# A change to a kernel

A Trainium2 kernel in raw Bass. Each change is traced through the code before it is run; then its result is given, and at the end why.

## The inputs

The reference program's inputs, by name, type and shape:

~~~text
x: float32 [6250, 256]
src: int32 [206250]
dst: int32 [206250]
edge_type_8: int32 [206250]
L0_gnn_weights: float32 [3, 8, 256, 256]
L0_gnn_roots: float32 [3, 256, 256]
L0_gnn_biases: float32 [3, 256]
L0_mix_ln1_g: float32 [256]
L0_mix_ln1_b: float32 [256]
L0_mix_Wx: float32 [256, 256]
L0_mix_bx: float32 [256]
L0_mix_Wq: float32 [32, 4]
L0_mix_Wk: float32 [32, 4]
L0_mix_Wv: float32 [32, 32]
L0_mix_Wo: float32 [256, 256]
L0_mix_bo: float32 [256]
L0_mix_ln2_g: float32 [256]
L0_mix_ln2_b: float32 [256]
L0_mix_W1: float32 [256, 1024]
L0_mix_b1: float32 [1024]
L0_mix_W2: float32 [1024, 256]
L0_mix_b2: float32 [256]
L0_ffn_router_w: float32 [8, 256]
L0_ffn_w1: float32 [8, 256, 256]
L0_ffn_b1: float32 [8, 256]
L0_ffn_w2: float32 [8, 256, 256]
L0_ffn_b2: float32 [8, 256]
~~~

## The kernel

This version passes the check below. Parts that the changes do not touch are left out, as marked.

~~~python
import numpy as np
import concourse.bass as bass
from concourse import mybir
from concourse.alu_op_type import AluOpType as ALU
from contextlib import ExitStack
FP32 = mybir.dt.float32
I32 = mybir.dt.int32
U32 = mybir.dt.uint32
ACT = mybir.ActivationFunctionType
AX = mybir.AxisListType
EPS = 1e-5
WIN = 125
WIN_A = 112
TILE = 128
TILES = 4
RING = 8
STATIC = 7
# ... lines 18 to 23 stand in the diff
    R = t["L0_gnn_weights"].shape[1]
    ROWS = R + 1
    K = D // 128
    NW = nodes // WIN
    assert nodes % WIN == 0 and NW % 2 == 0 and NW % LN1 == 0
    body_edges = TILE * TILES * RING
    BODIES = -(-edges // body_edges)
    CHUNKS = BODIES * RING
    UNITS = CHUNKS
    FILLED = -(-edges // (TILE * TILES))
    LAST_CHUNKS = FILLED - (BODIES - 1) * RING
    NT = CHUNKS * TILES
    TB = -(-NT // 128)
    full_tiles = edges // TILE
    rest = edges - full_tiles * TILE
    full_blocks = full_tiles // 128
    last_rows = full_tiles - full_blocks * 128
    H, DH = 8, 32
    KR = t["L0_mix_Wq"].shape[1]
    HK = H * KR
    FF = t["L0_mix_W1"].shape[1]
# ... lines 45 to 50 stand in the diff
    table_nodes = [a.rearrange("(n r) d -> n (r d)", r=R) for a in table]
# ... lines 52 to 57 stand in the diff
            return ctx.enter_context(nc.sbuf_tensor(name, shape, dt))
        def sem(name):
            return ctx.enter_context(nc.semaphore(name))
        ident = sb("ident", [128, 128])
        iota_win = sb("iota_win", [128, 2 * WIN])
        win_base = sb("win_base", [128, NW])
        neg_half = sb("neg_half", [WIN, 1])
        zero_col = sb("zero_col", [128, 1])
        act_warm = sb("act_warm", [128, 1])
        ones_row = sb("ones_row", [HK, WIN])
        head_mask = sb("head_mask", [HK, D])
        iota_e = sb("iota_e", [WIN, E])
# ... lines 70 to 75 stand in the diff
        bias_bc = sb("bias_bc", [WIN, 3, D])
        y_stage = [sb(f"y_stage{i}", [WIN, ROWS * D]) for i in range(2)]
        x_in = [sb(f"x_in{i}", [WIN, D]) for i in range(2)]
        xn_rows = [sb(f"xn_in{i}", [128, D]) for i in range(2)]
        xn_in = [a[0:WIN, :] for a in xn_rows]
        base_in = [sb(f"base_in{i}", [WIN, D]) for i in range(2)]
        hT_rows = [sb(f"hT{i}", [128, K, 128]) for i in range(2)]
        hT = [a[:, :, 0:WIN] for a in hT_rows]
        h_sum = sb("h_sum", [WIN, D])
        xhat = sb("xhat", [WIN, D])
        xhatT = sb("xhatT", [128, K, WIN])
        xnT = sb("xnT", [128, K, WIN])
        x_bufs = [*x_in, *base_in]
        stats = sb("stats", [WIN, 6])
        mv = sb("mv", [WIN, 2])
        stats0 = sb("stats0", [WIN, 6])
        mv0 = [sb(f"mv0_{i}", [WIN, 2]) for i in range(2)]
        rstd = [sb(f"rstd{i}", [WIN, 1]) for i in range(2)]
        ln1_mv = sb("ln1_mv", [WIN, NW, 2])
        ln1_scale = sb("ln1_scale", [WIN, NW])
        ln1_shift = sb("ln1_shift", [WIN, NW])
        Wx = sb("Wx", [128, K, D])
        Wo = sb("Wo", [128, K, D])
        Wqkv = sb("Wqkv", [128, BDW])
        NV = 5 * K + FJ + 2 * E * K
        vectors = sb("vectors", [128, NV])
        cols = vectors[:, 0:5 * K].rearrange("p (i k) -> p i k", k=K)
        b1_col = vectors[:, 5 * K:5 * K + FJ]
        b1e = vectors[:, 5 * K + FJ:5 * K + FJ + E * K].rearrange("p (e k) -> p e k", k=K)
        rwT = vectors[:, 5 * K + FJ + E * K:NV].rearrange("p (e k) -> p k e", k=K)
        mix_bc = sb("mix_bc", [WIN, 2, D])
        qk_all = sb("qk_all", [WIN, NW * K, 2 * QK])
        kexp = sb("kexp", [WIN, NW, HK])
# ... lines 109 to 111 left out
        big = sb("big", [128, big_cols])
# ... lines 113 to 150 left out
        LAST, MORE, PASSES, FREES = 0, NW, 2 * NW, 2 * NW + 1
        bounds = sb("bounds", [1, 2 * NW + 2], I32)
        bounds_f = sb("bounds_f", [NW, 8])
        bounds_row = qk_all[0:1, :, :].rearrange("p a b -> p (a b)")[:, 0:7 * NB_INTS].rearrange("p (i n) -> p i n", i=7)
        PREP = TB * 128
        prep_i = big[:, 0:PREP].bitcast(I32)
        prep_f = big[:, PREP:2 * PREP]
        prep_d = big[:, 2 * PREP:3 * PREP].bitcast(I32)
        prep_df = big[:, 3 * PREP:4 * PREP]
        prep_t = big[:, 4 * PREP:5 * PREP].bitcast(I32)
        assert 5 * PREP <= big_cols
        SP_ = max(n for n in range(1, 129) if edges % n == 0)
        ordC = edges // SP_
        assert 3 * ordC <= RING * TILES * D
        order_a = ring[:, 0:ordC].bitcast(I32)
        order_b = ring[:, ordC:2 * ordC].bitcast(I32)
        order_c = ring[:, 2 * ordC:3 * ordC]
# ... lines 168 to 170 left out
        assert 5 * PREP + UNITS <= big_cols
# ... lines 172 to 185 left out
        edges_loaded = sem("edges_loaded")
        prep_chain = sem("prep_chain")
        prep_ready = sem("prep_ready")
        firsts_spread = sem("firsts_spread")
        prep_tr = sem("prep_tr")
        prep_ev = sem("prep_ev")
        bounds_tr = sem("bounds_tr")
        bounds_done = sem("bounds_done")
        W_loaded = sem("W_loaded")
        W0_loaded = [sem(f"W0_loaded{b}") for b in range(4)]
        gnn_bias_loaded = sem("gnn_bias_loaded")
        mix_loaded = sem("mix_loaded")
        moe_loaded = sem("moe_loaded")
        ff_loaded = sem("ff_loaded")
        x0_loaded = [sem(f"x0_loaded{i}") for i in range(4)]
        x_loaded = [sem(f"x_loaded{i}") for i in range(2)]
        xn_loaded = [sem(f"xn_loaded{i}") for i in range(2)]
        base_loaded = [sem(f"base_loaded{i}") for i in range(2)]
        var_ready = sem("var_ready")
        rstd_ready = sem("rstd_ready")
        router_chain = sem("router_chain")
        b2_taken = sem("b2_taken")
        dve_chain = sem("dve_chain")
        xn_ready = sem("xn_ready")
        ln1_ready = sem("ln1_ready")
        ln1_vars = sem("ln1_vars")
        ln1_scaled = sem("ln1_scaled")
        xn_stored = [sem(f"xn_stored{i}") for i in range(2)]
        tr_done = sem("tr_done")
        hT_ready = sem("hT_ready")
        y_done = sem("y_done")
        y_evac_act = sem("y_evac_act")
        y_evac_dve = sem("y_evac_dve")
# ... lines 219 to 224 stand in the diff
        more_ready = [sem(f"more_ready{i}") for i in range(2)]
        more_used = [sem(f"more_used{i}") for i in range(2)]
        nodes_moved = sem("nodes_moved")
        summed = sem("summed")
        xhat_ready = sem("xhat_ready")
        mixT_done = sem("mixT_done")
        xhatT_ready = sem("xhatT_ready")
        xnT_ready = sem("xnT_ready")
        xm_done = sem("xm_done")
        xmT_ready = sem("xmT_ready")
        qkv_done = sem("qkv_done")
        qk_copied = sem("qk_copied")
        v_copied = sem("v_copied")
        mid_dve = sem("mid_dve")
        mid_ops = sem("mid_ops")
        mid_act = sem("mid_act")
        mid_pe = sem("mid_pe")
        q_ready = sem("q_ready")
        qT_done = sem("qT_done")
        qT_ready = sem("qT_ready")
        attn_done = sem("attn_done")
        ff_done = sem("ff_done")
        gelu_done = sem("gelu_done")
        ffo_done = sem("ffo_done")
        res_ready = sem("res_ready")
        res_stored = sem("res_stored")
        tanh_ready = sem("tanh_ready")
        t_ready = sem("t_ready")
        logits_done = sem("logits_done")
        lmax_ready = sem("lmax_ready")
        rexp_ready = sem("rexp_ready")
        comb_ready = sem("comb_ready")
        combT_done = sem("combT_done")
# ... lines 258 to 273 left out
        def apart(eng):
            eng.sem_inc(waits_apart, 1)
        def stored_before(phase, turn, parity=0):
            whole = 32 if phase == 0 else 48
            earlier = (32 + 48 * (phase - 1)) * (NW // 2) if phase else 0
            return earlier + turn * whole + (4 * 16 * phase if parity else 0)
        S_CHAIN, P2_CHAIN, P3_CHAIN, R_CHAIN = 3, 15, 13, 9
        block = ctx.enter_context(nc.Block())
        def read_int(eng, at, top):
            ap = bounds[0:1, bass.ds(at, 1)] if not isinstance(at, int) else bounds[0:1, at:at + 1]
            return eng.value_load(ap, min_val=0, max_val=top)
        PREP_AT, ROWS_AT = 6, 7
# ... lines 286 to 304 left out
        def _(sp):
            for i in range(1, 4):
                sp.dma_start(x_bufs[i][:, :], t["x"][i * WIN:(i + 1) * WIN, :]).then_inc(x0_loaded[i], 16)
            sp.wait_ge(x0_loaded[3], 16)
            for b in range(4):
                sp.wait_ge(W0_loaded[b], 16 * K)
            sp.wait_ge(prep_zeroed, 1)
            for name, dst in (("src", prep_i), ("edge_type_8", prep_t), ("dst", prep_d)):
                a = t[name]
                v = dst[:, 0:TB * 128].rearrange("p (b f) -> p b f", f=128)
                if full_blocks:
                    sp.dma_start(v[:, 0:full_blocks, :], a[0:full_blocks * 128 * TILE]
                                 .rearrange("(b p f) -> p b f", p=128, f=TILE)).then_inc(edges_loaded, 16)
                sp.dma_start(v[0:last_rows, full_blocks, :],
                             a[full_blocks * 128 * TILE:full_tiles * TILE]
                             .rearrange("(p f) -> p f", f=TILE)).then_inc(edges_loaded, 16)
                sp.dma_start(v[last_rows:last_rows + 1, full_blocks, 0:rest],
                             a[full_tiles * TILE:edges].rearrange("(p f) -> p f", p=1)).then_inc(edges_loaded, 16)
            a = t["dst"]
            sp.dma_start(order_a[0:SP_, :], a.rearrange("(p f) -> p f", p=SP_)).then_inc(edges_loaded, 16)
            sp.dma_start(order_b[0:SP_ - 1, :], a[1:1 + (SP_ - 1) * ordC]
                         .rearrange("(p f) -> p f", p=SP_ - 1)).then_inc(edges_loaded, 16)
            sp.dma_start(order_b[SP_ - 1:SP_, 0:ordC - 1], a[1 + (SP_ - 1) * ordC:edges]
                         .rearrange("(p f) -> p f", p=1)).then_inc(edges_loaded, 16)
            for l in range(3):
                sp.dma_start(bias_bc[:, l, :], t["L0_gnn_biases"][l:l + 1, :].broadcast_to([WIN, D])
                              ).then_inc(gnn_bias_loaded, 16)
            sp.wait_ge(consts_made, 5)
            n_mix = 0
            def mix(dst, src):
                nonlocal n_mix
                n_mix += 1
                sp.dma_start(dst, src).then_inc(mix_loaded, 16)
            mix(root0, t["L0_gnn_roots"][0].rearrange("(k p) e -> p k e", p=128))
            mix(Wx[:, :, :], t["L0_mix_Wx"].rearrange("(k p) e -> p k e", p=128))
            mix(Wo[:, :, :], t["L0_mix_Wo"].rearrange("(k p) e -> p k e", p=128))
            for i, name in enumerate(("ln1_g", "ln1_b", "bx", "ln2_g", "ln2_b")):
                mix(vector_rows[i * K:(i + 1) * K, :], t["L0_mix_" + name].rearrange("(k p) -> k p", p=128))
            at = 5 * K + FJ
            mix(vector_rows[5 * K:at, :], t["L0_mix_b1"].rearrange("(j p) -> j p", p=128))
            mix(vector_rows[at:at + E * K, :], t["L0_ffn_b1"].rearrange("e (k p) -> (e k) p", p=128))
            mix(vector_rows[at + E * K:NV, :], t["L0_ffn_router_w"].rearrange("e (k p) -> (e k) p", p=128))
            mix(mix_bc[:, 0, :], t["L0_mix_bo"].unsqueeze(0).broadcast_to([WIN, D]))
            mix(mix_bc[:, 1, :], t["L0_mix_b2"].unsqueeze(0).broadcast_to([WIN, D]))
            for j in range(4):
                mix(Wqkv[j * DH:(j + 1) * DH, j * KR:(j + 1) * KR], t["L0_mix_Wq"])
                mix(Wqkv[j * DH:(j + 1) * DH, QK + j * KR:QK + (j + 1) * KR], t["L0_mix_Wk"])
# ... lines 352 to 372 stand in the diff
            nc.gpsimd.memset(prep_i[:, lo:TB * 128], 0)
            nc.gpsimd.memset(prep_t[:, lo:TB * 128], 0)
            nc.gpsimd.memset(order_b[:, ordC - 1:ordC], PADDED)
            nc.gpsimd.memset(prep_d[:, lo:TB * 128], PADDED).then_inc(prep_zeroed, 1)
            nc.gpsimd.memset(ident[:], 1.0).then_inc(consts_made, 1)
            pool.wait_ge(consts_made, 1)
            nc.gpsimd.affine_select(out=ident[:], in_=ident[:], compare_op=ALU.is_equal, fill=0.0,
                                    base=0, pattern=[[-1, 128]], channel_multiplier=1).then_inc(consts_made, 1)
            nc.gpsimd.iota(iota_win[:, :], pattern=[[1, 2 * WIN]], base=0, channel_multiplier=0,
                           allow_small_or_imprecise_dtypes=True)
            nc.gpsimd.iota(win_base[:, :], pattern=[[WIN, NW]], base=0, channel_multiplier=0,
                           allow_small_or_imprecise_dtypes=True)
            nc.gpsimd.iota(iota_e[:, :], pattern=[[1, E]], base=0, channel_multiplier=0,
                           allow_small_or_imprecise_dtypes=True)
            nc.gpsimd.iota(thresholds[:, :], pattern=[[0, 1]], base=WIN, channel_multiplier=WIN,
                           allow_small_or_imprecise_dtypes=True)
            nc.gpsimd.memset(neg_half[:], -0.5)
            for i in range(2):
                nc.gpsimd.memset(xn_rows[i][:, :], 0.0)
            nc.gpsimd.memset(zero_col[:], 0.0)
            nc.gpsimd.memset(ones_row[:], 1.0)
            nc.gpsimd.memset(ones_col[:], 1.0)
            nc.gpsimd.memset(Wqkv[:], 0.0)
            nc.gpsimd.memset(head_mask[:], 1.0).then_inc(consts_made, 1)
            pool.wait_ge(consts_made, 3)
            mask = head_mask[:, :].rearrange("p (h d) -> p h d", h=H)
            nc.gpsimd.affine_select(out=mask, in_=mask, compare_op=ALU.is_ge, fill=0.0,
                                    base=0, pattern=[[-KR, H], [0, DH]], channel_multiplier=1).then_inc(consts_made, 1)
            pool.wait_ge(consts_made, 4)
            nc.gpsimd.affine_select(out=mask, in_=mask, compare_op=ALU.is_ge, fill=0.0,
                                    base=KR - 1, pattern=[[KR, H], [0, DH]], channel_multiplier=-1).then_inc(consts_made, 1)
            def ln1_scales(turn):
                c0, c1 = (turn - 1) * LN1, turn * LN1
                pool.wait_ge(ln1_vars, turn)
                nc.gpsimd.tensor_tensor(ln1_scale[:, c0:c1], ln1_mv[:, c0:c1, 1],
                                        neg_half[:, :].broadcast_to([WIN, LN1]), ALU.pow).then_inc(ln1_scaled, 1)
            pool.wait_ge(consts_made, 5)
            for w in range(NW):
                pool.wait_ge(var_ready, w + 1)
                nc.gpsimd.tensor_tensor(rstd[w % 2][:, :], mv0[w % 2][:, 1:2], neg_half[:, :],
                                        ALU.pow).then_inc(rstd_ready, 1)
                if w > LN1 and w % LN1 == 1:
                    ln1_scales(w // LN1)
            ln1_scales(NW // LN1)
            pool.wait_ge(bounds_done, 1)
            passes = read_int(pool, PASSES, NW)
            pool.wait_ge(prep_ev, 2 * TB + 1)
            for l in range(3):
                for i in range(2):
                    pool.wait_ge(table_stored[i], stored_before(l + 1, 0, i))
                with pool.Fori(0, passes) as p:
                    before = pool.snap((passes * l + p) * CHUNKS)
                    for chunk in range(CHUNKS):
                        s = chunk % RING
                        if chunk >= CHUNKS - RING + LAST_CHUNKS:
                            continue
# ... lines 429 to 434 stand in the diff
                            assert n > 0
                            nc.gpsimd.indirect_dma_start(
                                ring[0:n, c * D:(c + 1) * D], None, table[l],
                                bass.IndirectOffsetOnAxis(ap=gather_idx[0:n, tile:tile + 1].bitcast(U32), axis=0)
                                ).then_inc(gathered[s][j // HALF], 16)
        @block.scalar
        def _(act):
            def evac_y(phase, win, blocks):
                w, parity, turn = win
                T = w + phase * NW
                if 0 in blocks and not (phase == 0 and isinstance(w, int) and w < 2):
                    act.wait_ge(table_stored[parity], stored_before(phase, turn, parity))
                for b in blocks:
                    act.wait_ge(y_done, products_before(phase, w) + (ORDERS[phase].index(b) + 1))
                    nc.scalar.copy(y_stage[parity][:, b * 2 * D:(b + 1) * 2 * D],
                                   BANK[phase][b][0:WIN, 0:2 * D]).then_inc(y_evac_act, 1)
            def store_y(phase, win):
                w, parity, _ = win
                T = w + phase * NW
                act.wait_ge(y_evac_act, T * 3 + 3)
                act.wait_ge(y_evac_dve, dve_blocks_before(phase, w + 1))
                for p0, p1 in ((0, WIN_A), (WIN_A, WIN)):
                    act.dma_start(table_nodes[phase][bass.ds(w * WIN + p0, p1 - p0), :],
                                  y_stage[parity][p0:p1, 0:R * D]).then_inc(table_stored[parity], 16)
                if phase:
                    act.dma_start(rows(base_dram[phase - 1], w), y_stage[parity][:, R * D:ROWS * D]
                                  ).then_inc(table_stored[parity], 16)
            def evac_and_store(phase, win):
                w, parity, _ = win
                def store(c0, c1):
                    for p0, p1 in ((0, WIN_A), (WIN_A, WIN)):
                        act.dma_start(table_nodes[phase][w * WIN + p0:w * WIN + p1, c0 * D:c1 * D],
                                      y_stage[parity][p0:p1, c0 * D:c1 * D]).then_inc(table_stored[parity], 16)
# ... lines 468 to 471 left out
                if phase:
                    act.wait_ge(y_evac_dve, dve_blocks_before(phase, w) + 2)
                    act.dma_start(rows(base_dram[phase - 1], w), y_stage[parity][:, R * D:ROWS * D]
                                  ).then_inc(table_stored[parity], 16)
                evac_y(phase, win, (2,))
                act.wait_ge(y_evac_act, (phase * NW + w) * 3 + 2)
                store(4, 6)
                evac_y(phase, win, (3,))
                act.wait_ge(y_evac_act, (phase * NW + w) * 3 + 3)
                store(6, 8)
            def warm(function):
                nc.scalar.activation(act_warm[:, :], zero_col[:, :], function)
            def copy_hT(phase, win, function=ACT.Copy):
                w, parity, _ = win
                act.wait_ge(tr_done, w + ((phase - 1) * NW + 1))
                nc.scalar.activation(hT[parity][:, :, :], ps_tr[:, 0:K * WIN].rearrange("p (k n) -> p k n", k=K),
                                     function).then_inc(hT_ready, 1)
            def rows(a, w):
                return a[bass.ds(w * WIN, WIN), :]
            def load_W(l):
                for k in range(K):
                    act.dma_start(W[:, k, 0:R * D].rearrange("p (r e) -> p r e", r=R),
                                  t["L0_gnn_weights"][l, :, k * 128:(k + 1) * 128, :]
                                  .rearrange("r p e -> p r e")).then_inc(W_loaded, 16)
                if l:
                    act.dma_start(W[:, :, R * D:ROWS * D],
                                  t["L0_gnn_roots"][l].rearrange("(k p) e -> p k e", p=128)).then_inc(W_loaded, 16)
            act.dma_start(x_bufs[0][:, :], rows(t["x"], 0)).then_inc(x0_loaded[0], 16)
            for b in ORDERS[0]:
                for k in range(K):
                    act.dma_start(W[:, k, b * 2 * D:(b + 1) * 2 * D].rearrange("p (r e) -> p r e", r=2),
                                  t["L0_gnn_weights"][0, 2 * b:2 * b + 2, k * 128:(k + 1) * 128, :]
                                  .rearrange("r p e -> p r e")).then_inc(W0_loaded[b], 16)
            act.wait_ge(consts_made, 5)
            warm(ACT.Copy)
            def phase0(cur, prev):
                w, parity, turn = cur
                act.wait_ge(xn_ready, w + 1)
# ... lines 510 to 515 stand in the diff
                evac_y(0, win, (0, 2, 3))
                store_y(0, win)
            windows(act, phase0, lambda win: evac_and_store(0, win))
            act.wait_ge(y_done, products_before(1, 0))
            load_W(1)
            for i in range(2):
                act.wait_ge(table_stored[i], stored_before(1, 0, i))
                act.wait_ge(xn_stored[i], 16 * (NW // 2))
            act.wait_ge(mix_loaded, 16 * N_MIX)
            def load_base(l, w, parity):
                if l * NW + w >= 2:
                    act.wait_ge(summed, l * NW + w - 1)
                act.dma_start(base_in[parity][:, :], rows(base_dram[l - 1], w)).then_inc(base_loaded[parity], 16)
            def phase1(cur, prev):
                w, parity, turn = cur
                if not (isinstance(w, int) and w == NW - 1):
                    if prev:
                        act.wait_ge(xhat_ready, w)
                    act.dma_start(xn_in[1 - parity][:, :], rows(xn_dram, w + 1)).then_inc(xn_loaded[1 - parity], 16)
                act.wait_ge(xn_loaded[parity], turn * 16 + 16)
                nc.scalar.activation(xhat[:, :], xn_in[parity][:, :], ACT.Identity,
                                     scale=ln1_scale[:, bass.ds(w, 1)],
                                     bias=ln1_shift[:, bass.ds(w, 1)]).then_inc(xhat_ready, 1)
                if prev:
                    copy_hT(1, prev, ACT.Relu)
                act.wait_ge(mixT_done, w + 1)
                for k in range(K):
                    last = nc.scalar.activation(xhatT[:, k, :], ps_a[:, k * WIN:(k + 1) * WIN], ACT.Identity,
                                                scale=cols[:, 0, k:k + 1], bias=cols[:, 1, k:k + 1])
                last.then_inc(xhatT_ready, 1)
                nc.scalar.copy(xnT[:, :, :], ps_a[:, K * WIN:2 * K * WIN].rearrange("p (k n) -> p k n", k=K)
                               ).then_inc(xnT_ready, 1)
                if prev:
# ... lines 549 to 554 left out
            def projections(w):
# ... lines 556 to 561 left out
                nc.scalar.copy(v_all[:, bass.ds(w, 1), 0:D].rearrange("p w (c d) -> p (w c) d", c=K),
# ... lines 563 to 578 left out
            for i in range(2):
                act.wait_ge(table_stored[i], stored_before(2, 0, i))
# ... lines 581 to 585 left out
            def copy_q(w):
                nc.scalar.copy(q_cur[:, :].rearrange("p (c j) -> p c j", c=K),
                               qk_all[:, bass.ds(w * K, K), 0:QK]).then_inc(q_ready, 1)
            copy_q(0)
            def phase2(cur, prev):
                w, parity, turn = cur
# ... lines 592 to 611 left out
            def take_q(w):
                act.wait_ge(qT_done, w + 1)
                nc.scalar.copy(qT[:, :], ps_a[0:HK, 0:WIN]).then_inc(qT_ready, 1)
# ... lines 615 to 647 left out
            for i in range(2):
                act.wait_ge(table_stored[i], stored_before(3, 0, i))
            act.wait_ge(res_stored, 16 * NW)
            def phase3(cur, prev):
                w, parity, turn = cur
# ... lines 653 to 670 left out
            def gelus3(win, experts_of):
                w = win[0]
                for e in experts_of:
# ... lines 674 to 680 left out
                    if e == 4:
                        act.wait_ge(combT_done, w + 1)
                        nc.scalar.copy(combT[:, :], ps_a[0:E, 256:256 + WIN]).then_inc(combT_ready, 1)
# ... lines 684 to 703 left out
        def _(dve):
            def evac_y(phase, win, block=None):
                w, parity, turn = win
                if block != 4:
                    if not (phase == 0 and w < 2):
                        dve.wait_ge(table_stored[parity], stored_before(phase, turn, parity))
                    dve.wait_ge(y_done, products_before(phase, w) + 1)
                    nc.vector.tensor_copy(y_stage[parity][:, 2 * D:4 * D], BANK[phase][1][0:WIN, 0:2 * D]).then_inc(y_evac_dve, 1)
                if phase and block != 1:
                    dve.wait_ge(y_done, products_before(phase, w) + 3)
                    nc.vector.tensor_tensor(y_stage[parity][:, R * D:ROWS * D], BANK[phase][4][0:WIN, 0:D],
                                            bias_bc[:, phase, :], ALU.add).then_inc(y_evac_dve, 1)
            def rsqrt(chain, done, var):
# ... lines 717 to 720 left out
                chain(nc.vector.tensor_scalar(bits.bitcast(I32), v.bitcast(I32), 1, None,
                                              ALU.logical_shift_right), done)
                chain(nc.vector.tensor_scalar(y.bitcast(I32), bits.bitcast(I32), -1.0, float(0x5F3759DF),
# ... lines 724 to 730 left out
            row = bounds_row
            last_units, starts, more_of, all_last, all_more = (row[:, i, 0:NW] for i in (0, 1, 2, 3, 4))
            repeats, frees = row[:, 5, 0:1], row[:, 5, 1:2]
            general, regular, fewest = row[:, 6, 0:1], row[:, 6, 1:2], row[:, 6, 2:3]
            def gather_rows():
                dve.wait_ge(edges_loaded, 16 * EDGE_DMAS)
                nc.vector.scalar_tensor_tensor(out=prep_f, in0=prep_i, scalar=float(R), in1=prep_t,
                                               op0=ALU.mult, op1=ALU.add)
                nc.vector.tensor_copy(prep_df, prep_d).then_inc(prep_ready, 1)
# ... lines 740 to 754 left out
            def regular_case():
                dve.wait_ge(bounds_tr, 1)
                once(nc.vector.tensor_copy(row[:, 0, 0:NW + 1], ps_a[0:1, 0:NW + 1]))
                once(nc.vector.tensor_scalar(general, row[:, 0, NW:NW + 1], 0.5, None, ALU.is_gt))
                once(nc.vector.tensor_scalar(last_units, last_units, -1.0, 0.0, ALU.add, ALU.max))
                once(nc.vector.memset(row[:, 0, NW - 1:NW], float(FILLED - 1)))
# ... lines 761 to 768 left out
            def unit_tables():
# ... lines 770 to 773 left out
                left = CHUNKS - FILLED + 1
                once(nc.vector.tensor_scalar(frees, general, float(NW - left), float(left), ALU.mult, ALU.add))
                for at, values, whole in ((LAST, last_units, all_last), (MORE, more_of, all_more)):
                    once(nc.vector.tensor_scalar(values, values, regular, None, ALU.mult))
                    nc.vector.scalar_tensor_tensor(out=bounds[0:1, at:at + NW], in0=whole, scalar=general,
                                                   in1=values, op0=ALU.mult, op1=ALU.add)
                nc.vector.tensor_copy(bounds[0:1, PASSES:PASSES + 2], row[:, 5, 0:2]).then_inc(bounds_done, 1)
# ... lines 781 to 783 left out
            def prepare(w):
                if w == PREP_AT:
                    gather_rows()
                if w in (PREP_AT + 3, PREP_AT + 5):
                    out_of_order((w - PREP_AT - 3) // 2)
# ... lines 789 to 815 left out
            def phase0(cur, prev):
                w, parity, turn = cur
                if w + 1 < NW:
                    statistics(w + 1)
                if w >= 2:
                    dve.wait_ge(xn_stored[parity], turn * 16)
# ... lines 822 to 838 left out
            assert chain0.n == S_CHAIN * NW
# ... lines 840 to 843 left out
            start = dve.alloc_register("start_dve")
            done = dve.alloc_register("done_dve")
            dve.reg_mov(done, 1)
            frees_left = dve.snap(read_int(dve, FREES, NW))
            def whole_number(reg, top):
                return dve.snap(reg, min_val=0, max_val=top)
            def onehots(out, n, nodes, col, count):
                return nc.vector.tensor_tensor(
                    out, targets[:, bass.ds(col, count)].unsqueeze(2).broadcast_to([128, count, n]),
                    nodes.unsqueeze(1).broadcast_to([128, count, n]), ALU.is_equal)
# ... lines 854 to 856 left out
            def unit(l, w, i):
# ... lines 858 to 860 left out
                if i == STATIC - 1:
                    pos = dve.snap(read_int(dve, LAST + w, LAST_TOP))
                    dve.reg_mov(start, pos)
                else:
                    pos = dve.snap(whole_number(start, LAST_TOP) + i)
                col = dve.snap((pos % UNITS) * TILES)
# ... lines 867 to 871 left out
                onehots(onehot[i][:, :, :], WIN, nodes_next[(w - 1) % 2] if ahead else nodes_now[w % 2], col,
                        TILES).then_inc(onehot_ready, 1)
            def more_units(l, w):
                first = dve.snap(whole_number(start, LAST_TOP) + (STATIC - 1))
                with dve.Fori(first, dve.snap(first + read_int(dve, MORE + w, UNITS))) as pos:
                    n = whole_number(done, MORE_TOP)
                    col = dve.snap((pos % UNITS) * TILES)
                    for h in range(2):
                        dve.wait_ge(more_used[h], n)
                        apart(dve)
                        onehots(onehot_more[h][:, :, :], WIN, nodes_now[w % 2],
                                dve.snap(col + h * HALF), HALF).then_inc(more_ready[h], 1)
                    dve.reg_mov(done, dve.snap(n + 1))
# ... lines 885 to 906 left out
                    for i in range(FIRST):
                        unit(l, w, i)
                if l != 1:
                    layer_begun(l)
                for w in range(NW):
                    prev = window(w - 1) if w else None
                    if prev:
                        summing(l, w - 1)
                        set_nodes(w)
                    body(window(w), prev, units(w))
                summing(l, NW - 1)
                tail(window(NW - 1))
            def free_rest():
                with dve.Fori(0, frees_left) as _:
                    dve.sem_inc(slots_free, 1)
            def phase1(cur, prev, step):
                w = cur[0]
                step(3, 4, 5)
                if prev:
                    evac_y(1, prev, 1)
                step(6)
                if prev:
                    evac_y(1, prev, 4)
                if w < NW - 1:
                    take_qk(w)
            def take_qk(w):
                dve.wait_ge(qkv_done, w + 1)
                dve.wait_ge(v_copied, w + 1)
                nc.vector.tensor_copy(qk_all[:, w * K:(w + 1) * K, :],
                                      ps_c[0:WIN, 0:K * BDW].rearrange("p (c d) -> p c d", c=K)[:, :, 0:2 * QK]
                                      ).then_inc(qk_copied, 1)
            def phase1_tail(win):
                evac_y(1, win)
# ... lines 940 to 945 stand in the diff
            dve.wait_ge(v_copied, NW)
            q4 = qk_all[:, :, 0:QK].rearrange("p n (h r) -> p n h r", r=KR)
            qmax_b = qk_max[:, :, :].unsqueeze(3).broadcast_to([WIN, NW * K, 4, KR])
            once(nc.vector.tensor_reduce(qk_max[:, :, :], q4, axis=AX.X, op=ALU.max))
            nc.vector.tensor_tensor(q4, q4, qmax_b, ALU.subtract).then_inc(mid_dve, 1)
            k_by_col = qk_all[:, :, QK:2 * QK].rearrange("p (w c) j -> p c j w", c=K)
            nc.vector.tensor_reduce(kmax_part[:, :].rearrange("p (c j) -> p c j", c=K), k_by_col,
                                    axis=AX.X, op=ALU.max).then_inc(mid_ops, 1)
            dve.wait_ge(mid_pe, 1)
            once(nc.vector.tensor_reduce(kmax[:, :], ps_a[0:HK, 0:WIN], axis=AX.X, op=ALU.max))
            nc.vector.tensor_scalar(kdiag[:, :], ident[0:HK, 0:HK], kmax[:, :], None, ALU.mult).then_inc(mid_ops, 1)
            dve.wait_ge(mid_pe, 2)
            kb = ps_b[0:WIN, 0:HK].rearrange("p (c j) -> p c j", c=K)
            for c in range(K):
                last = nc.vector.tensor_tensor(
                    kexp[:, :, c * QK:(c + 1) * QK],
                    qk_all[:, :, QK:2 * QK].rearrange("p (w c) j -> p w c j", c=K)[:, :, c, :],
                    kb[:, c, :].unsqueeze(1).broadcast_to([WIN, NW, QK]), ALU.subtract)
            last.then_inc(mid_dve, 1)
            dve.wait_ge(mid_act, 1)
            once(nc.vector.tensor_reduce(qk_sum[:, :, :], q4, axis=AX.X, op=ALU.add))
            once(nc.vector.reciprocal(qk_sum[:, :, :], qk_sum[:, :, :]))
            nc.vector.tensor_tensor(q4, q4, qk_sum[:, :, :].unsqueeze(3).broadcast_to([WIN, NW * K, 4, KR]),
                                    ALU.mult).then_inc(mid_dve, 1)
            dve.wait_ge(mid_pe, 3)
            once(nc.vector.reciprocal(kv_recip[:, :], ps_c[0:HK, D:VW]))
            once(nc.vector.tensor_scalar(kv_scaled[:, :], ps_c[0:HK, 0:D], kv_recip[:, :], None, ALU.mult))
            nc.vector.tensor_tensor(kv[:, :], kv_scaled[:, :], head_mask[:, :], ALU.mult).then_inc(mid_ops, 1)
            dve.wait_ge(mid_pe, 4)
            nc.vector.tensor_copy(kvT[:, :, :], ps_a[:, 0:K * HK].rearrange("p (k j) -> p k j", k=K)).then_inc(mid_ops, 1)
            dve.wait_ge(mid_pe, 5)
            nc.vector.tensor_copy(kvWo[:, :], ps_b[0:HK, 0:D]).then_inc(mid_ops, 1)
            def phase2(cur, prev, step):
                w, parity, turn = cur
# ... lines 980 to 989 left out
            def attended(cur):
                w, parity, turn = cur
                done = w * P2_CHAIN + NW * S_CHAIN
                chain = Chain(dve_chain, dve)
                dve.wait_ge(xn_loaded[parity], turn * 16 + (16 + 16 * (NW // 2)))
                dve.wait_ge(x_loaded[parity], turn * 16 + 16)
# ... lines 996 to 1007 left out
                assert chain.n == P2_CHAIN, chain.n
# ... lines 1009 to 1021 left out
            def layer_out(cur):
                w, parity, turn = cur
# ... lines 1024 to 1026 left out
                dve.wait_ge(xn_loaded[parity], turn * 16 + (16 + 2 * 16 * (NW // 2)))
# ... lines 1028 to 1036 left out
                if not (isinstance(w, int) and w < 2):
                    dve.wait_ge(out_stored[parity], turn * 16)
# ... lines 1039 to 1044 left out
            def router(win):
# ... lines 1046 to 1065 left out
                assert chain.n == R_CHAIN, chain.n
            def take(win, experts):
                w, parity, turn = win
# ... lines 1069 to 1082 left out
            def phase3(cur, prev, step):
                step(3)
                if prev:
                    assert layer_out(prev) == P3_CHAIN
# ... lines 1087 to 1103 left out
            def phase3_tail(win):
                assert layer_out(win) == P3_CHAIN
# ... lines 1106 to 1109 left out
        def _(pe):
            pe.sem_inc(slots_free, RING)
            for h in range(2):
                pe.sem_inc(more_used[h], 1)
            pe.wait_ge(consts_made, 5)
            def transposed_rows(b):
                if b == 0:
                    pe.wait_ge(prep_ready, 1)
                else:
                    pe.wait_ge(prep_ev, 2 * b)
                for src, half in ((prep_f, 0), (prep_df, 1)):
# ... lines 1121 to 1126 left out
            def firsts_to_blocks():
                pe.wait_ge(prep_ev, 2 * TB)
                firsts = targets[0:1, 0:NT].rearrange("p (c j) -> p c j", j=TILES)[:, :, 0]
# ... lines 1130 to 1180 left out
            start = pe.alloc_register("start_pe")
            done = pe.alloc_register("done_pe")
            pe.reg_mov(done, 1)
            passes = pe.snap(read_int(pe, PASSES, NW))
            landed = None
            def whole_number(reg, top):
                return pe.snap(reg, min_val=0, max_val=top)
            def add_tile(w, lhsT, slot, j, first=False, last=False):
                return nc.tensor.matmul(ps_out[w % 2][0:WIN, 0:D], lhsT,
                                        ring[:, bass.ds(slot + j * D, D)], start=first, stop=last)
            def unit(l, w, i):
# ... lines 1192 to 1195 left out
                pos = pe.snap(whole_number(start, LAST_TOP) + (0 if last else i))
                slot = pe.snap((pos % RING) * (TILES * D))
# ... lines 1198 to 1200 left out
                for j in range(TILES):
                    if j % HALF == 0:
                        pe.wait_ge(halves_ready, pos * (TILES // HALF) + landed + j // HALF)
                    mm = add_tile(w, onehot[i][:, j, :], slot, j, i == 0 and j == 0, last and j == TILES - 1)
                    if i and j == 0:
                        mm.then_inc(slots_free, 1)
                mm.then_inc(onehot_used, 1)
            def more_units(l, w):
                first = pe.snap(whole_number(start, LAST_TOP) + (STATIC - 1))
                with pe.Fori(first, pe.snap(first + read_int(pe, MORE + w, UNITS))) as pos:
                    n = whole_number(done, MORE_TOP)
                    slot = pe.snap((pos % RING) * (TILES * D))
                    for h in range(2):
                        pe.wait_ge(halves_ready, pos * (TILES // HALF) + landed + h)
                        pe.wait_ge(more_ready[h], n)
                        for j in range(HALF):
                            mm = add_tile(w, onehot_more[h][:, j, :], slot, h * HALF + j)
                            if h == 0 and j == 0:
                                mm.then_inc(slots_free, 1)
                        mm.then_inc(more_used[h], 1)
                    pe.reg_mov(done, pe.snap(n + 1))
            def layer_begun(l):
                nonlocal landed
                landed = pe.snap(passes * (l * CHUNKS * (TILES // HALF)) + 1)
# ... lines 1225 to 1482 left out
def kernel(**inputs):
# ... lines 1484 to 1487 left out
    for name, value in inputs.items():
        a = np.ascontiguousarray(value)
        arrays[f"in_{name}_dram"] = a
        t[name] = nc.dram_tensor(f"in_{name}_dram", a.shape, mybir.dt.from_np(a.dtype), kind="ExternalInput").ap()
    t["out"] = nc.dram_tensor(_OUT, arrays["in_x_dram"].shape, FP32, kind="ExternalOutput").ap()
# ... lines 1493 to 1495 left out
~~~

## The check

Each version is built for the chip and then run in the instruction-level simulator with its race detector on. The run must end, and the outputs must be finite and agree with the reference within bounds. A version can fail by a data race, a semaphore race, a deadlock, NaN or inf, wrong values, a read of memory that it has not written, or a refusal by the build. The simulator fills memory that was never written with NaN and refuses most reads of bytes that still belong to an earlier tile. The race detector takes semaphore waits and drains, with what follows from them, as order. Queue order serves between TensorE's matmuls and transposes, except in the row-tile case below; on another engine it does not order a compute instruction's write after an earlier compute instruction's read, whatever the distance. It also counts as data races, when nothing orders them, two engines on one PSUM bank and 32-partition quadrant, reads included; two matmuls from different row tiles of one tiling mode into one bank and quadrant; and two Pool instructions in which different Q7 cores both read or both write the same 16 partitions, the cores being counted from each operand's start partition. A wait on an engine's compute instruction covers its earlier compute instructions. Most reads of SBUF or PSUM bytes last written under another tensor's name are refused, padding included.

## Change 1, to the kernel above

~~~diff
--- before.py
+++ after.py
@@ -18,6 +18,8 @@
 FIRST = 3
 HALF = 2
 LN1 = 5
+TURNS = 3
+ROWS_A_HALF = 3
 def gps_program(nc, t):
     nodes, D = t["x"].shape
     edges = t["src"].shape[0]
@@ -45,6 +47,12 @@
     FJ = FF // 128
     E = t["L0_ffn_w1"].shape[0]
     PADDED = 1 << 20
+    GROUP = TURNS * RING
+    GROUPS = (BODIES - 1) // TURNS
+    OWN = GROUP - 1
+    FETCHES = -(-TILE // ROWS_A_HALF)
+    COPY_AT = 2 * GROUP - 4
+    assert FETCHES <= COPY_AT - 1
     QK = 4 * KR
     BDW = 2 * QK + 128
     table = [nc.dram_tensor(f"table{l}", [nodes * R, D], FP32).ap() for l in range(3)]
@@ -52,6 +60,7 @@
     base_dram = [nc.dram_tensor(f"base{l}", [nodes, D], FP32).ap() for l in (1, 2)]
     xn_dram = nc.dram_tensor("xn_scratch", [nodes, D], FP32).ap()
     res_dram = nc.dram_tensor("res_scratch", [nodes, D], FP32).ap()
+    own_rows = nc.dram_tensor("own_rows", [GROUPS, TILE], I32).ap()
     with ExitStack() as ctx:
         ctx.enter_context(nc.allow_non_contiguous_dma(reason="a few vectors go to a feature a partition"))
         def sb(name, shape, dt=FP32):
@@ -70,6 +79,8 @@
         gather_idx = sb("gather_idx", [128, TB * 128], I32)
         targets = sb("targets", [128, TB * 128])
         ring = sb("ring", [128, RING * TILES * D])
+        own_tile = sb("own_tile", [128, D])
+        rows_now = sb("rows_now", [1, TILE], I32)
         onehot = [sb(f"onehot{i}", [128, TILES, WIN]) for i in range(STATIC)]
         onehot_more = [sb(f"onehot_more{i}", [128, HALF, WIN]) for i in range(2)]
         W = sb("W", [128, K, ROWS * D])
@@ -219,6 +230,11 @@
         table_stored = [sem(f"table_stored{i}") for i in range(2)]
         gathered = [[sem(f"gathered{s}_{h}") for h in range(TILES // HALF)] for s in range(RING)]
         halves_ready = sem("halves_ready")
+        rows_whole = sem("rows_whole")
+        rows_kept = sem("rows_kept")
+        rows_read = sem("rows_read")
+        rows_landed = sem("rows_landed")
+        own_landed = sem("own_landed")
         slots_free = sem("slots_free")
         onehot_ready = sem("onehot_ready")
         onehot_used = sem("onehot_used")
@@ -352,21 +368,72 @@
                 mix(Wqkv[j * DH:(j + 1) * DH, 2 * QK + j * DH:2 * QK + (j + 1) * DH], t["L0_mix_Wv"])
             mix(b2e[:, :], t["L0_ffn_b2"])
             assert n_mix == N_MIX
+            sp.wait_ge(rows_whole, 1)
+            for g in range(GROUPS):
+                tile = (g * GROUP + OWN) * TILES + TILES - 1
+                b, p = tile // 128, tile % 128
+                sp.dma_start(own_rows[g:g + 1, :], prep_t[p:p + 1, b * 128:(b + 1) * 128]).then_inc(rows_kept, 16)
+            sp.wait_ge(rows_kept, 16 * GROUPS)
             sp.wait_ge(bounds_done, 1)
             passes = read_int(sp, PASSES, NW)
-            with sp.Fori(0, sp.snap(passes * 3)) as p:
-                before = [sp.snap(p * (of_slot * 16 * HALF) + 16 * HALF) for of_slot in (BODIES, BODIES - 1)]
-                with sp.Fori(0, BODIES - 1) as turn:
-                    landed = [sp.snap(turn * (16 * HALF) + n) for n in before]
+            four = [sp.alloc_register(f"row{i}") for i in range(4)]
+            def fetch_row(l, r):
+                if r % 4 == 0:
+                    sp.load(four, rows_now[0:1, r:r + 4])
+                row = sp.snap(four[r % 4], min_val=0, max_val=nodes * R - 1)
+                sp.dma_start(own_tile[r:r + 1, :], table[l][bass.ds(row, 1), :]).then_inc(rows_landed, 16)
+            def own_to_ring(chunk):
+                sp.wait_ge(rows_landed, 16 * TILE)
+                sp.sem_clear(rows_landed)
+                sp.wait_ge(slots_free, chunk + 1)
+                c = (OWN % RING) * TILES + TILES - 1
+                sp.dma_start(ring[:, c * D:(c + 1) * D], own_tile[:, :]).then_inc(own_landed, 16)
+            for l in range(3):
+                for i in range(2):
+                    sp.wait_ge(table_stored[i], stored_before(l + 1, 0, i))
+                with sp.Fori(0, passes) as p:
+                    round_ = sp.snap(passes * l + p)
+                    before = [sp.snap(round_ * (of_slot * 16 * HALF) + 16 * HALF) for of_slot in (BODIES, BODIES - 1)]
+                    chunks = sp.snap(round_ * CHUNKS)
+                    before_fewer = sp.snap(round_ * ((BODIES - 1) * 16 * HALF - 16 * GROUPS) + 16 * HALF)
+                    with sp.Fori(0, GROUPS) as group:
+                        sp.dma_start(rows_now[:, :], own_rows[bass.ds(group, 1), :]).then_inc(rows_read, 16)
+                        done = sp.snap((round_ * GROUPS + group) * 16 + 16)
+                        sp.wait_ge(rows_read, done)
+                        at = 0
+                        for turn in range(TURNS):
+                            landed = [sp.snap(group * (TURNS * 16 * HALF) + n + turn * (16 * HALF)) for n in before]
+                            own = turn == TURNS - 1
+                            fewer = sp.snap(group * (TURNS * 16 * HALF - 16) + before_fewer + (turn * 16 * HALF - 16 * own))
+                            for s in range(RING):
+                                for h in range(TILES // HALF):
+                                    if (s, h) == (OWN % RING, TILES // HALF - 1):
+                                        sp.wait_ge(gathered[s][h], fewer)
+                                        if own:
+                                            sp.wait_ge(own_landed, done)
+                                    else:
+                                        sp.wait_ge(gathered[s][h], landed[s >= LAST_CHUNKS])
+                                    sp.sem_inc(halves_ready, 1)
+                                    for r in range(at * ROWS_A_HALF, min((at + 1) * ROWS_A_HALF, TILE)):
+                                        fetch_row(l, r)
+                                    at += 1
+                                    if at == COPY_AT:
+                                        own_to_ring(sp.snap(group * GROUP + chunks + OWN))
+                    with sp.Fori(GROUPS * TURNS, BODIES - 1) as turn:
+                        landed = [sp.snap(turn * (16 * HALF) + n) for n in before]
+                        fewer = sp.snap(turn * (16 * HALF) + before_fewer - 16 * GROUPS)
+                        for s in range(RING):
+                            for h in range(TILES // HALF):
+                                if (s, h) == (OWN % RING, TILES // HALF - 1):
+                                    sp.wait_ge(gathered[s][h], fewer)
+                                else:
+                                    sp.wait_ge(gathered[s][h], landed[s >= LAST_CHUNKS])
+                                sp.sem_inc(halves_ready, 1)
                     for s in range(RING):
                         for h in range(TILES // HALF):
-                            sp.wait_ge(gathered[s][h], landed[s >= LAST_CHUNKS])
+                            if s < LAST_CHUNKS:
+                                sp.wait_ge(gathered[s][h], sp.snap(before[0] + (BODIES - 1) * 16 * HALF))
                             sp.sem_inc(halves_ready, 1)
-                for s in range(RING):
-                    for h in range(TILES // HALF):
-                        if s < LAST_CHUNKS:
-                            sp.wait_ge(gathered[s][h], sp.snap(before[0] + (BODIES - 1) * 16 * HALF))
-                        sp.sem_inc(halves_ready, 1)
         @block.gpsimd
         def _(pool):
             lo = full_blocks * 128
@@ -429,6 +496,8 @@
                         pool.wait_ge(slots_free, before + (chunk + 1))
                         apart(pool)
                         for j in range(TILES):
+                            if chunk < GROUPS * GROUP and chunk % GROUP == OWN and j == TILES - 1:
+                                continue
                             c = s * TILES + j
                             tile = chunk * TILES + j
                             n = min(TILE, edges - tile * TILE)
@@ -510,6 +579,9 @@
                 act.dma_start(rows(xn_dram, w), xn_in[parity][:, :]).then_inc(xn_stored[parity], 16)
                 if w + 4 < NW:
                     act.dma_start(x_bufs[w % 4][:, :], rows(t["x"], w + 4)).then_inc(x0_loaded[w % 4], 16)
+                if w == PREP_AT + 2:
+                    act.wait_ge(prep_ready, 1)
+                    nc.scalar.copy(prep_t[:, :], prep_f[:, :]).then_inc(rows_whole, 1)
                 if prev:
                     phase0_tail(prev)
             def phase0_tail(win):
@@ -940,6 +1012,7 @@
                 free_rest()
                 layer_begun(1)
                 take_qk(win[0])
+            dve.wait_ge(rows_kept, 16 * GROUPS)
             nc.vector.memset(v_all[:, :, D:VW], 1.0)
             layer(0, phase1, phase1_tail)
             dve.wait_ge(qk_copied, NW)
~~~

### Trace

1. Hunks in order.
- Constants: `TURNS = 3`, `ROWS_A_HALF = 3`, so `GROUP` = 24, `OWN` = 23, `FETCHES` = 43, `COPY_AT` = 44.
- DRAM: `own_rows`. SBUF: `own_tile` [128, D], `rows_now` [1, 128].
- Semaphores: `rows_whole`, `rows_kept`, `rows_read`, `rows_landed`, `own_landed`.
- SP keeps row lists in DRAM, fetches 128 rows by single DMAs, copies them to ring slot 7 tile 3, and recounts `gathered[7][1]`.
- Pool skips that tile. ACT overwrites `prep_t` at w = 8. DVE waits for `rows_kept` before the `v_all` memset.

2. Constants. `assert FETCHES <= COPY_AT - 1` is 43 <= 43 and holds. Fetches happen at `at` = 0..42, three rows each, the last giving 126 and 127. Loads occur at r = 0, 4, ..., 124, each before its four registers are used, so every register is fresh when snapped. The last load reads columns 124:128, in bounds.

3. Row numbers. `gather_rows` computes src*R + type into `prep_f`. ACT waits `prep_ready` 1, which is incremented by the DVE instruction after the one that reads `prep_t`. Could ACT overwrite `prep_t` under that read? No: a wait on an engine's compute instruction covers its earlier compute instructions. PE reads `prep_f` at the same time, read against read. The float values are whole and far below 2^24, so the copy to int32 is exact. `w == PREP_AT + 2` is met by a Python integer, since `w + 4 < NW` stands beside it.

4. Layout. The edge load puts tile b*128 + p at partition p, columns b*128 onward. SP takes tile (g*24 + 23)*4 + 3: for g = 0 it is 95, b = 0, p = 95; for g = 1 it is 191, b = 1, p = 63. The gather uses `gather_idx[0:n, tile:tile + 1]` with the same tile number. Row r of `own_tile` is therefore edge r of that tile, as wanted. These tiles lie in bodies before the last, so all 128 edges exist.

5. Startup cycle? SP waits `rows_whole` only after issuing the edge loads and the mix loads. ACT at w = 8 needs DVE's w = 6 work, which needs `edges_loaded`, issued earlier by SP. DVE waits `rows_kept` only after its phase 0. No cycle appears.

6. Reuse of `big`. SP's DMAs read `prep_t` until `rows_kept` is full. DVE's memset of `v_all` waits 16*GROUPS, the exact total. ACT also writes `v_all` in `projections`, after PE work. PE's first unit needs `halves_ready`, which SP increments only after its own wait on `rows_kept`. Whether projection 0 follows a unit on PE stands in left-out lines; the shown lines give no conflict.

7. `own_rows` is written by DMA, then read by `sp.dma_start(rows_now...)`. `sp.wait_ge(rows_kept, 16 * GROUPS)` orders them. `rows_read` reaches (round*GROUPS + group)*16 + 16 at each trip, equal to `done`, before the first load.

8. `rows_now` is overwritten in the next group: can a load still be reading it? Each loaded value addresses a row DMA, and `sp.wait_ge(rows_landed, 16 * TILE)` waits for all 128 of them before the next group's DMA. Those DMAs were issued after the loads, so the loads are complete.

9. `rows_landed`. 128 DMAs give 2048, and the wait is for exactly 2048. All increments have arrived when `sem_clear` runs; the next ones come from DMAs that the same engine issues afterwards. The Trainium skill's DMA page warns that a partial value of a shared semaphore proves nothing; here the full total is awaited.

10. `own_tile` reuse. The copy to the ring is issued at `at` = 44. The last half of the group, (7, 1) in turn 2, waits `own_landed >= done`. The next group's first `fetch_row` follows. Group 0 of round 0 gives 16, group 1 gives 32. The overwrite is ordered after the read.

11. Ring slot 7, tile 3. The previous writer was chunk 15's gather, whose wait on `gathered[7][1]` was passed at the end of turn 1. The previous reader was PE's chunk 15. `slots_free >= chunk + 1` = 24 is the threshold that Pool uses for chunk 23. With 8 initial credits it means 16 releases, the sixteenth on the first matmul of unit 16, behind all matmuls of unit 15. For the next write, chunk 31 by Pool, `slots_free` 32 needs PE beyond chunk 23, and PE waited on `halves_ready`, incremented after `own_landed`. Both directions are closed.

12. Does SP's stop at `own_to_ring` starve PE? Halves 0..43 have been announced, that is chunks 0..21. The sixteenth release needs only half 32. Pool keeps its chunk order and does not wait on SP. PE positions rise with the `more_units` loop before the last static unit. No cycle is found. Other chunks of the group need nothing from the copied tile.

13. Counts on `gathered[7][1]`. A normal chunk adds 32, an own chunk 16, so a group adds 80. Group 0: `fewer` = 32, 64, 80. Group 1: 112, 144, 160. After G groups the tail asks for turn*32 + 32 - 16G, where turn starts at 3G, so 80G + 32. A round adds (BODIES-1)*32 - 16G provided slot 7 is absent from the last body.

14. Is slot 7 absent from the last body? The base for `fewer` uses BODIES-1, so it needs LAST_CHUNKS < 8. `assert n > 0` and a nonzero `rest` require a tile count that is a multiple of 4 with a partial last tile. An edge count of 150000 fits: 1172 tiles, FILLED 293, BODIES 37, LAST_CHUNKS 5, GROUPS 12. With LAST_CHUNKS 8 the final wait would ask 16*GROUPS too much. Nothing printed makes the bad case likely. With BODIES-1 = 36 the tail loop is empty.

15. Table reads. SP waits both `table_stored[i]` at `stored_before(l + 1, 0, i)`, the thresholds that Pool uses, before any row of `table[l]`. The stores for layer l+1 need halves of layer l, all of which SP announces before the next wait. Each layer has its own table, so no later store writes what is being read.

16. Legality. ACT copies fp32 to int32 in SBUF; the DMAs move equal dtypes on HWDGE; a row DMA starts at any partition. SBUF grows by 4*D + 512 bytes per partition; the total cannot be formed. The four-register `load` is a builder form the passing code does not print.

17. Weighing. The riskiest access is the copy of `own_tile` into slot 7, closed by `sp.wait_ge(slots_free, chunk + 1)` and by the `own_landed` wait before `halves_ready` rises. Remaining doubt lies in LAST_CHUNKS, in left-out uses of `big`, and in the multi-register load. The forecast is that the version passes.

Verdict before the run: it passes the check (chance of passing: 75 in 100).

### Result

The version passed the check. It also gave the right result on a Trainium2 chip.

## Why change 1 passed

A near version failed with a data race:

~~~text
RaceCondition: Single-core race (core 0)
WRITE(big) without proper synchronization with prior op READ(big) that updates rows_kept to 16, but this WRITE only waited on rows_kept >= 0. The prior op is SDMA packets on HWDGE queue of SP (qSPDynamicHW) engines 0 (#44 on engine 0).
Prior Instruction I-104 :  SP DMACopy wait:S[rows_whole]>=1 out=[dt.int32@own_rows_set:[[128, 1], [1, 128]]] in=[dt.int32@big_set+1227406:[[12850, 1], [1, 128]]] queue=qSPDynamicHW mode=Copy oob_is_err=True cce_op=AluOpType.bypass single_packet=False ant_dge_precooked=True  update:S[rows_kept]+=16
[cut]
~~~

From that version to this one (the hunks that bear on the fault; 4 others are left out):

~~~diff
--- before.py
+++ after.py
@@ -999,4 +1013,5 @@
                 layer_begun(1)
                 take_qk(win[0])
+            dve.wait_ge(rows_kept, 16 * GROUPS)
             nc.vector.memset(v_all[:, :, D:VW], 1.0)
             layer(0, phase1, phase1_tail)
~~~

The place most easily broken is the reuse of `big`. SP's kept-row DMAs read `prep_t`, which is `big[:, 4 * PREP:5 * PREP]`, while DVE, once its phase 0 is done, goes on to `nc.vector.memset(v_all[:, :, D:VW], 1.0)`. In this version `dve.wait_ge(rows_kept, 16 * GROUPS)` stands before that memset. All GROUPS DMAs add 16 each, so only the full total passes.

The near version lacks exactly that wait. Its message names a read of `big` that updates `rows_kept` to 16 and a later write that "only waited on rows_kept >= 0". The input offset 1227406 is 95 * 12850 + 6656: partition 95, column 6656, the first kept tile, with 4 * PREP = 6656. The writer is not named; it is likely the `v_all` memset, since the added wait stands directly before it. That `v_all` lies in `big` is in left-out lines.

The deciding rule is that a DMA's read of its source ends for another engine by its completion semaphore. The message enforces this, and the Trainium skill's DMA page says that only the full count means all data landed. `rows_whole` orders ACT's write before these reads, but nothing after them. Whether the near version would go wrong on a chip: not run.

The trace in hindsight. Step 6 decided it: it tied the memset to the exact total of `rows_kept`. Step 17 ranked the copy into the ring as riskiest, while the near version broke at `big`.

Step 14's sample is false for this input: "BODIES 37, LAST_CHUNKS 5, GROUPS 12". The message gives PREP = 6656 / 4 = 1664, so TB = 13, BODIES is 49 to 52 and GROUPS 16 or 17. "With BODIES-1 = 36 the tail loop is empty" falls with it; emptiness depends on BODIES.

The pass settles that LAST_CHUNKS is below 8, that the space suffices and that the build takes the four-register load. Steps 6 and 17 leaned on left-out lines for `big`; step 14 guessed the edge count.

To carry over. When a change adds a DMA that reads a scratch region late, find the next tenant of those bytes and check that its first writer waits for the full completion count of every such DMA.
